# A change to a kernel

A Trainium2 kernel in raw Bass. Each change is traced through the code before it is run; then its result is given, and at the end why.

## The inputs

The reference program's inputs, by name, type and shape:

~~~text
x: float32 [16, 128, 1024]
ctx_4096: float32 [16, 128, 1024]
g_xattn: float32 [2]
g_ffn: float32 [2]
L0_xattn_Wq: float32 [128, 128]
L0_xattn_bq: float32 [128]
L0_xattn_Wk: float32 [128, 128]
L0_xattn_bk: float32 [128]
L0_xattn_Wv: float32 [128, 128]
L0_xattn_bv: float32 [128]
L0_xattn_Wo: float32 [128, 128]
L0_xattn_bo: float32 [128]
L0_ffn_gamma: float32 [1024]
L0_ffn_beta: float32 [1024]
L0_ffn_w1: float32 [1024, 1024]
L0_ffn_b1: float32 [1024]
L0_ffn_w3: float32 [1024, 1024]
L0_ffn_b3: float32 [1024]
L1_xattn_Wq: float32 [1024, 1024]
L1_xattn_bq: float32 [1024]
L1_xattn_Wk: float32 [1024, 1024]
L1_xattn_bk: float32 [1024]
L1_xattn_Wv: float32 [1024, 1024]
L1_xattn_bv: float32 [1024]
L1_xattn_interference: float32 [16, 4, 4]
L1_xattn_amp: float32 [1]
L1_xattn_Wo: float32 [1024, 1024]
L1_xattn_bo: float32 [1024]
L1_ffn_gate_w: float32 [2752, 1024]
L1_ffn_up_w: float32 [2752, 1024]
L1_ffn_down_w: float32 [1024, 2752]
L1_ffn_gate_a: float32 [16, 1024]
L1_ffn_gate_b: float32 [2752, 16]
L1_ffn_up_a: float32 [16, 1024]
L1_ffn_up_b: float32 [2752, 16]
L1_ffn_down_a: float32 [16, 2752]
L1_ffn_down_b: float32 [1024, 16]
~~~

## The kernel

This version passes the check below. Parts that the changes do not touch are left out, as marked.

~~~python
from contextlib import ExitStack
import concourse.bass as bass
from concourse import mybir
F32 = mybir.dt.float32
F32R = mybir.dt.float32r
BF16 = mybir.dt.bfloat16
I32 = mybir.dt.int32
ALU = mybir.AluOpType
ACT = mybir.ActivationFunctionType
AX = mybir.AxisListType
P = 128
B = 16
D = 1024
NK = D // P
# ... lines 15 to 19 left out
    def sb(self, name, shape, dt=F32):
        return self.ctx.enter_context(self.nc.sbuf_tensor(f"{self.tag}_{name}", shape, dt))
    def ps(self, name, shape, dt=F32):
        return self.ctx.enter_context(self.nc.psum_tensor(f"{self.tag}_{name}", shape, dt))
    def sem(self, name):
        return self.nc.alloc_semaphore(name=f"{self.tag}_{name}")
# ... lines 26 to 29 left out
def wait_apart(eng, settled, *waits):
    waits = [(sem, value if isinstance(value, int) else eng.to_reg(value)) for sem, value in waits]
    eng.wait_ge(settled, 1)
    for sem, value in waits:
        eng.wait_ge(sem, value)
def window_attention(nc, x_in, ctx_in, gates, wq, wk, wv, wo, bq, bk, bv, bo, x_out):
    H, W = 8, 16
    HD = P // H
    G, NG = 32, P // 32
# ... lines 39 to 43 left out
    XS = 5
# ... lines 45 to 47 left out
        cond = s.sb("cond", [P, 2, D])
# ... lines 49 to 51 left out
        vt = s.sb("vt", [P, NK, P])
# ... lines 53 to 56 left out
        on = s.sb("on", [P, D])
# ... lines 58 to 60 left out
        bias = s.sb("bias", [P, 4])
# ... lines 62 to 64 left out
        ident = s.sb("ident", [P, P])
# ... lines 66 to 75 left out
        mx = s.sb("mx", [P, NK * H])
# ... lines 77 to 85 left out
        S = {n: s.sem(n) for n in names}
        xl = [s.sem(f"xl{i}") for i in range(XS)]
# ... lines 88 to 106 left out
            def store(b):
                sp.wait_ge(S["res"], b + 1)
                sp.dma_start(x_out[b], y[:, :]).then_inc(S["out"], 16)
            def store_values(n):
                sp.wait_ge(S["sbv"], 2 * n + 2)
                if n >= 2:
                    sp.wait_ge(vld[n % 2], 16 * H * (n // 2))
                sp.dma_start(vs[n % 2, PAD:PAD + D, :].rearrange("(k p) c -> p k c", p=P), vt[:, :, :]).then_inc(S["vst"], 16)
# ... lines 115 to 288 left out
                dve.tensor_reduce(mx[:, :], scu, AX.X, ALU.max).then_inc(S["mx"], 1)
            def shift(n):
                dve.wait_ge(S["mx"], n + 1)
                dve.tensor_tensor(scu, scu, mx[:, :].unsqueeze(2).to_broadcast([P, NK * H, W]), ALU.subtract).then_inc(S["sub"], 1)
# ... lines 293 to 303 left out
            def result(b):
                dve.wait_ge(S["wo"], b + 1)
                past(dve, "out", 16 * b)
                dve.scalar_tensor_tensor(out=y[:, :], in0=pvp[:, :], scalar=bias[:, 3:4],
                                         in1=x[:, b % XS, :], op0=ALU.add, op1=ALU.add).then_inc(S["res"], 1)
# ... lines 309 to 420 left out
def layer_norm_steps(nc, dve, S, n, src, st, mv, rstd_ready, tag=""):
# ... lines 422 to 428 left out
def quantized_ffn_queries(nc, x_in, gates, gamma, beta, w1, b1, w3, b3, x_out, wq_in, bq, mixing, amp, q_out):
    QMAX = 127.0
    MAGIC = 1.5 * 2 ** 23
    M = mixing.shape[2]
    NW = 2 * NK
    with ExitStack() as ctx:
# ... lines 435 to 437 left out
        rows = s.sb("rows", [P, 4, D])
        qwh = s.sb("qwh", [P, NK, NK, P], F32R)
        qwl = s.sb("qwl", [P, NK, NK, P], F32R)
        xt = [s.sb(f"xt{i}", [P, 2, NK, 2 * P], F32R) for i in range(2)]
# ... lines 442 to 453 left out
        ident = s.sb("ident", [P, P])
        identb = s.sb("identb", [P, P], BF16)
        ones = s.sb("ones", [P, P])
        diag = s.sb("diag", [P, 2, P])
        gm = s.sb("gm", [P, P // M, M])
        mt = s.sb("mt", [P, NK, M])
        am = s.sb("am", [P, 2])
        braw = s.sb("braw", [P, NK])
        bmix = s.sb("bmix", [P, NK])
# ... lines 463 to 473 left out
        raw = [xn, h, u, r, v]
        NR = len(raw)
        mix = y[:, :].rearrange("p (k g m) -> p k g m", k=NK, m=M)
# ... lines 477 to 481 left out
        gps = s.ps("gps", [P, 2, 512])
# ... lines 483 to 487 left out
        S = {n: s.sem(n) for n in names}
        qo = [s.sem(f"qo{i}") for i in range(2)]
        wld = [s.sem(f"wld{i}") for i in range(NR)]
        qld = [s.sem(f"qld{i}") for i in range(4)]
# ... lines 492 to 508 left out
            def store(b):
                sp.wait_ge(S["res"], b + 1)
                sp.dma_start(x_out[b], y[:, :]).then_inc(S["out"], 16)
            def store_queries(c, m):
                sp.wait_ge(S["ge"], NK * c + 2 * m + 2)
                sp.dma_start(q_out.rearrange("b p n t -> p b n t")[:, 2 * c:2 * c + 2, 2 * m:2 * m + 2, :],
                             yq[m % 2][:, :, :, :]).then_inc(qo[m % 2], 16)
# ... lines 516 to 571 left out
            pool.tensor_copy(identb[:, :], ident[:, :]).then_inc(S["c1"], 1)
# ... lines 573 to 592 left out
            def weights(n):
                i, ob = n // NK, n % NK
                act.wait_ge(S["wt"], n + 1)
                act.copy(wt[:, i, :, P * ob:P * ob + P], tb[:, :, :]).then_inc(S["wte"], 1)
                act.wait_ge(S["dg"], n + 1)
                if i:
                    act.activation(swb[:, 1, P * ob:P * ob + P], sbc[:, n % 2, :], ACT.Copy, scale=g[:, 1:2]).then_inc(S["swb"], 1)
                else:
                    act.copy(swb[:, 0, P * ob:P * ob + P], sbc[:, n % 2, :]).then_inc(S["swb"], 1)
# ... lines 602 to 707 left out
                dve.tensor_tensor(qwl[:, n, :, :], wps[:, :, :], qwh[:, n, :, :], ALU.subtract).then_inc(S["ql"], 1)
            def mixer():
                dve.wait_ge(S["mixl"], 48)
                dve.tensor_scalar(am[:, 1:2], am[:, 0:1], 0.1, None, ALU.mult).then_inc(S["am"], 1)
                dve.wait_ge(S["am"], 1)
                dve.tensor_scalar(mt[:, :, :], mt[:, :, :], am[:, 1:2], None, ALU.mult).then_inc(S["mt"], 1)
# ... lines 714 to 718 left out
                dve.tensor_tensor(mixf, mixf, ident[:, :].unsqueeze(1).to_broadcast([P, NK, P]), ALU.add).then_inc(S["mix"], 1)
# ... lines 720 to 739 left out
                dve.tensor_tensor(x[:, n % 4, :], x[:, n % 4, :], rows[:, 3, :], ALU.add).then_inc(S["xb"], 1)
# ... lines 741 to 769 left out
            def result(n):
                dve.wait_ge(S["mm2"], n + 1)
                dve.wait_ge(S["out"], 16 * n)
                dve.scalar_tensor_tensor(out=y[:, :], in0=ps2[:, :], scalar=sv[:, 0:1], in1=swb[:, 1, :],
                                         op0=ALU.mult, op1=ALU.mult).then_inc(S["t2"], 1)
                dve.wait_ge(S["t2"], n + 1)
                dve.wait_ge(S["xb"], n + 1)
                dve.tensor_tensor(y[:, :], y[:, :], x[:, n % 4, :], ALU.add).then_inc(S["res"], 1)
# ... lines 778 to 852 left out
        def _(pe):
# ... lines 854 to 858 left out
            def weights(n):
                pe.wait_ge(S["wq"], n + 1)
                pe.wait_ge(S["wte"], n)
                turn(xq).then_inc(S["wt"], 1)
                pe.wait_ge(S["dge"], n + 1)
                pe.wait_ge(S["swb"], n)
                pe.matmul(sbc[:, n % 2, :], ones[:, :], diag[:, n % 2, :], start=True, stop=True).then_inc(S["dg"], 1)
# ... lines 866 to 947 left out
                queries(B // 2 - 2, n)
            for a in range(2):
                turn_y(B - 1, a)
# ... lines 951 to 957 stand in the diff
    def flat(rows):
        return rows.rearrange("r n -> (r n)").rearrange("(p c) -> p c", p=P)
    NB = w.shape[0] // P
    M = mixing.shape[2]
    NC = TOK // 512
    with ExitStack() as ctx:
        s = Scope(nc, ctx, tag)
        xh = s.sb("xh", [P, NK, TOK], F32R)
        xl = s.sb("xl", [P, NK, TOK], F32R)
        wraw = early["wraw"]
# ... lines 968 to 974 stand in the diff
        ident = s.sb("ident", [P, P])
        am = s.sb("am", [P, 2])
        braw = s.sb("braw", [P, NB])
# ... lines 978 to 983 stand in the diff
        bps = gps[:, 0, 0:NB]
# ... lines 985 to 994 stand in the diff
            sp.dma_start(am[:, 0:1], everywhere(amp, P)).then_inc(S["consts"], 16)
            sp.dma_start(braw[:, :], bias).then_inc(S["consts"], 16)
            def load_x(n):
                if n >= 2:
                    sp.wait_ge(S["xt"], n - 1)
                sp.dma_start(x[:, n % 2, :], x_in[n]).then_inc(xld[n % 2], 16)
            def load_w(n, i):
                sp.dma_start(wraw[i][:, :], w.rearrange("(o p) n -> o p n", p=P)[n]).then_inc(S["wld"], 16)
            load_x(0)
            load_x(1)
            load_w(0, 0)
            for n in range(2, 8):
                load_x(n)
            sp.wait_ge(S["wld"], 16)
# ... lines 1009 to 1036 stand in the diff
            pool.memset(ident[:, :], 0.0).then_inc(S["c1"], 1)
            pool.wait_ge(S["c1"], 1)
            pool.affine_select(out=ident[:, :], in_=ident[:, :], compare_op=ALU.not_equal, fill=1.0, base=0,
                               pattern=[[-1, P]], channel_multiplier=1)
            pool.affine_select(out=gm[:, :, :], in_=gm[:, :, :], compare_op=ALU.is_ge, fill=0.0, base=0,
                               pattern=[[-M, P // M], [0, M]], channel_multiplier=1).then_inc(S["c1"], 1)
# ... lines 1043 to 1048 stand in the diff
                act.dma_start(factors[:, at:at + width], flat(a)).then_inc(S["factors"], 16)
            def high(c):
                for n in range(4 * c, 4 * c + 4):
                    act.wait_ge(S["xt"], n + 1)
                    act.copy(xh[:, :, P * n:P * n + P], turned(n).rearrange("p (k t) -> p k t", t=P)).then_inc(S["xth"], 1)
            def weights(n, i):
                act.wait_ge(S["wp"], n + 1)
# ... lines 1056 to 1069 stand in the diff
            act.copy(bmix[:, :], bps).then_inc(S["bm"], 1)
            act.wait_ge(S["bm"], 1)
            for c in range(NC):
                if c + 1 < NC:
                    high(c + 1)
                if c == 2:
# ... lines 1076 to 1093 stand in the diff
            dve.wait_ge(S["c1"], 3)
            dve.tensor_scalar(am[:, 1:2], am[:, 0:1], 0.1, None, ALU.mult).then_inc(S["am"], 1)
            dve.wait_ge(S["am"], 1)
            dve.tensor_scalar(mt[:, :, :], mt[:, :, :], am[:, 1:2], None, ALU.mult).then_inc(S["mt"], 1)
            dve.wait_ge(S["mt"], 1)
            for k in range(NK):
                dve.tensor_tensor(mix[:, k, :, :], gm[:, :, :], mt[:, k, :].unsqueeze(1).to_broadcast([P, P // M, M]),
                                  ALU.mult).then_inc(S["mg"], 1)
            dve.wait_ge(S["mg"], NK)
            dve.tensor_tensor(mix[:, :, :, :].rearrange("p k g m -> p k (g m)"), mix[:, :, :, :].rearrange("p k g m -> p k (g m)"),
                              ident[:, :].unsqueeze(1).to_broadcast([P, NK, P]), ALU.add).then_inc(S["mix"], 1)
            def rest(c):
                for n in range(4 * c, 4 * c + 4):
                    dve.wait_ge(S["xth"], n + 1)
                    dve.tensor_tensor(xl[:, :, P * n:P * n + P], turned(n).rearrange("p (k t) -> p k t", t=P),
                                      xh[:, :, P * n:P * n + P], ALU.subtract).then_inc(S["xtl"], 1)
# ... lines 1110 to 1125 stand in the diff
            def turn(n):
                pe.wait_ge(xld[n % 2], 16 * (n // 2) + 16)
                if n >= 2:
                    pe.wait_ge(S["xtl"], n - 1 if n < 13 else n)
                for k in range(NK):
                    m = pe.transpose(turned(n)[:, P * k:P * k + P], x[:, n % 2, P * k:P * k + P], ident[:, :])
                m.then_inc(S["xt"], 1)
            def weights(n, i):
                pe.wait_ge(S["wld"], 16 * n + 16)
                pe.wait_ge(S["wl"], n)
                for k in range(NK):
# ... lines 1137 to 1143 stand in the diff
                    if first:
                        pe.wait_ge(S["xtl"], 4 * c + 4)
                        if c == 0:
# ... lines 1147 to 1152 stand in the diff
                        if first and c < NC - 1 and k % 2 == 0:
                            turn(4 * c + 4 + k // 2)
                        for a, (l, r) in enumerate(((wh, xh), (wh, xl), (wl, xh))):
                            m = pe.matmul(gps[:, c, :], l[i][:, k, :], r[:, k, 512 * c:512 * c + 512],
                                          start=(k == 0 and a == 0), stop=(k == NK - 1 and a == 2))
                    m.then_inc(S["g"], 1)
# ... lines 1159 to 1161 left out
            pe.wait_ge(S["mix"], 1)
            weights(0, 0)
            turn(3)
            for n in range(NB):
# ... lines 1166 to 1188 stand in the diff
    VW = 32
    SCALE = HD ** -0.5
    TURN, ATTEND, BACK = 2, 3, 4
    EVENTS = list("SSSSSSOSWSV")
    RING = len(EVENTS)
    WO_AT = {2: 4, 3: 5, 6: 6, 7: 7}
    with ExitStack() as ctx:
# ... lines 1196 to 1206 stand in the diff
        on = [s.sb(f"on{i}", [P, D]) for i in range(2)]
        oh = s.sb("oh", [P, NK, P], F32R)
        ol = s.sb("ol", [P, NK, P], F32R)
        x, xb, y, yn = early["wo"]
        st = s.sb("st", [P, 2, 6])
        mv = s.sb("mv", [P, 2])
        half = s.sb("half", [P, 1])
        rstd = s.sb("rstd", [P, 1])
# ... lines 1215 to 1221 stand in the diff
        tps = s.ps("tps", [P, U, P])
# ... lines 1223 to 1231 stand in the diff
                c, out = 0, []
                for ev in EVENTS:
                    if not (first and ev in "OW") and not (last and ev == "V"):
# ... lines 1235 to 1237 left out
            before = [("V", 0, 1)] if first else [(ev, c, 1) for ev, c, _ in events(False, False)]
            own = events(first, last)
            every = before + own
            for k, (ev, c, _) in enumerate(own):
                at = k + len(before) - 2
# ... lines 1243 to 1256 left out
        LAST = RING - 1
        def batches(eng, body):
# ... lines 1259 to 1261 left out
            with eng.Fori(1, (B - 2) // 2) as j:
                body(2 * j + 1, 1, False, False)
                body(2 * j + 2, 0, False, False)
            body(B - 1, 1, False, True)
        def lagging(b, c, lag):
# ... lines 1267 to 1283 stand in the diff
            sp.wait_ge(S["wowl"], 5)
            sp.dma_start(x[:, :], x_in[0]).then_inc(S["xl"], 16)
# ... lines 1286 to 1344 stand in the diff
                pool.wait_ge(S["aggr"], 2 * n + 2)
                pool.tensor_tensor(rstd[:, :], mv[:, 1:2], half[:, :], ALU.pow).then_inc(S["rstd"], 1)
            def residual(n):
                pool.wait_ge(S["xl"], 16 * n + 16)
                pool.wait_ge(S["gbo"], 1)
                if isinstance(n, int) and n == 0:
                    pool.wait_ge(S["wowl"], NK)
                pool.wait_ge(S["res"], n)
                pool.tensor_tensor(xb[:, :], x[:, :], gbo[:, :], ALU.add).then_inc(S["xb"], 1)
# ... lines 1354 to 1358 left out
        def _(act):
# ... lines 1360 to 1377 left out
            def body(b, par, first, last):
                for ev, c, k, holder in schedule(first, last):
# ... lines 1380 to 1393 left out
                    if ev == "O":
                        act.wait_ge(S["ov"], b)
                        act.copy(oh[:, :, :], ring[:, slot_of(par == 0, k), :, :]).then_inc(S["oh"], 1)
            batches(act, body)
# ... lines 1398 to 1401 left out
                evac_pv(n - NK + k - ATTEND, k - ATTEND)
            act.wait_ge(S["ov"], B)
            act.copy(oh[:, :, :], ring[:, LAST % 2, :, :]).then_inc(S["oh"], 1)
# ... lines 1405 to 1411 stand in the diff
                                         in1=woh[:, k, :], op0=ALU.mult, op1=ALU.subtract).then_inc(S["wowl"], 1)
            for k in range(4):
                wo_low(k)
            dve.wait_ge(S["ones"], 4)
            def values(par, sl, n):
                dve.wait_ge(S["vt"], n + 1)
                if not isinstance(n, int) or n >= 2:
                    dve.wait_ge(S["pv"], NK * (n - 1))
# ... lines 1420 to 1437 left out
                dve.tensor_tensor(ol[:, :, :], ring[:, sl, :, :], oh[:, :, :], ALU.subtract).then_inc(S["ol"], 1)
            def result(n, sl):
                dve.wait_ge(S["w"], n + 1)
                dve.wait_ge(S["xb"], n + 1)
                dve.wait_ge(S["out"], 16 * n)
                dve.tensor_tensor(y[:, :], rflat[:, sl, :], xb[:, :], ALU.add).then_inc(S["res"], 1)
# ... lines 1444 to 1447 left out
            def body(b, par, first, last):
                for ev, c, k, holder in schedule(first, last):
                    sl = slot_of(par == 0, k)
# ... lines 1451 to 1453 left out
                        dve.tensor_reduce(mx[:, c % 2, :], ring[:, sl, :, :], AX.X, ALU.max).then_inc(S["mx"], 1)
# ... lines 1455 to 1480 left out
            result(B - 1, (LAST + 1) % 2)
            dve.wait_ge(S["res"], B)
            norm_rows(B - 1)
        @block.tensor
# ... lines 1485 to 1502 stand in the diff
                pe.wait_ge(S["te"], i)
                for u in range(U):
                    m = pe.transpose(tps[:, u, :], e[:, c % 4, u, :], ident[:, :])
                m.then_inc(S["t"], 1)
            def attend(i, par, c, b):
                if c == 0:
                    pe.wait_ge(S["vaf"], b + 1)
                pe.wait_ge(S["te"], i + 1)
                pe.wait_ge(S["pve"], i)
# ... lines 1512 to 1536 left out
            def body(b, par, first, last):
                for ev, c, k, holder in schedule(first, last):
                    sl = slot_of(par == 0, k)
# ... lines 1540 to 1569 left out
def swiglu_ffn(nc, x_in, norm_in, gates, gate_wt, up_wt, down_wt, gate_a, up_a, gate_b, up_b, down_a, down_b, out):
    HID = gate_wt.shape[1]
    NF = -(-HID // P)
    LAST = NF - 1
    REST = HID - LAST * P
    NC = TOK // 512
# ... lines 1576 to 1582 left out
    with ExitStack() as ctx:
        s = Scope(nc, ctx, "g")
        base = -(-nc.sbuf_base // 32) * 32
        ctx.enter_context(nc.sbuf_tensor("g_arena", [P, LAST * SLOT + D], F32R))
        def at(name, slot, shape):
# ... lines 1588 to 1592 left out
        sl = [at(f"sl{i}", 21 + i * 0.1875, [P, 3, P]) for i in range(2)]
# ... lines 1594 to 1597 left out
        raw = [s.sb(f"raw{m}", [P, D]) for m in range(3)]
        act_out = s.sb("act_out", [P, 2, 512])
        xb = [s.sb(f"xb{i}", [P, D]) for i in range(2)]
        h = s.sb("h", [P, RING, 2, 256], F32R)
        ident = s.sb("ident", [P, P])
        g = s.sb("g", [P, 2])
        sg, hf = act_out[:, 0, :], act_out[:, 1, :]
        res = [xb[0][:, :], xb[1][:, :], raw[0][:, :], act_out[:, :, :].rearrange("p a n -> p (a n)")]
        ps = s.ps("ps", [P, 8, 512])
        gps = ps[:, 0:4, :].rearrange("p (b m) n -> p b m n", m=2)
# ... lines 1608 to 1610 left out
        BANK = (4, 6, 0, 2)
# ... lines 1612 to 1615 left out
        S = {n: s.sem(n) for n in names}
        xld = [s.sem(f"xld{i}") for i in range(10)]
        wld = [s.sem(f"wld{m}") for m in range(3)]
# ... lines 1619 to 1628 left out
        def parts(f, m):
# ... lines 1630 to 1811 left out
                pool.tensor_tensor(wt[m][i][:, 1, :], raw[m][:, :], wt[m][i][:, 0, :], ALU.subtract).then_inc(S["wl"], 1)
            low(0, 0, 0)
            low(0, 0, 1)
            def step(f, i):
                if is_last(f):
                    return
                low(f + 1, 1 - i, 0)
                if isinstance(f, int) and f == NF - 4:
                    pool.wait_ge(S["wp"], merged(f + 1, 0) + 1)
                    pool.memset(sl[1][0:UP, 0, REST:P].bitcast(F32), 0.0).then_inc(S["zl"], 1)
                if not is_last(f + 1):
                    low(f + 1, 1 - i, 1)
# ... lines 1824 to 1877 left out
            def step(f, i):
                for c in range(NC):
                    if isinstance(f, int) and f == 0 and c < NC - 1:
                        for n in range(TC * c + TC + 1, min(TC * c + 2 * TC + 1, NT)):
                            high_x(n)
                    gated(f, i, c)
                    if c < 2 and not is_last(f) and not (c and is_last(f + 1)):
                        high(f + 1, 1 - i, c)
                    if is_last(f):
                        for k in range(2 * c, 2 * c + 2):
                            high_down(k)
# ... lines 1889 to 1892 left out
        def _(dve):
# ... lines 1894 to 1913 left out
            def gated(f, i, c):
# ... lines 1915 to 1919 left out
                else:
                    src, rows = gps[:, c % 2, 1, :], slice(0, P)
# ... lines 1922 to 1924 left out
                to = h[rows, 2 * (c % 2):2 * (c % 2) + 2, :, :]
# ... lines 1926 to 1936 left out
            def step(f, i):
                for c in range(NC):
                    if isinstance(f, int) and f == 0 and c < NC - 1:
                        for n in range(TC * c + TC + 1, min(TC * c + 2 * TC + 1, NT)):
                            low_x(n)
                    gated(f, i, c)
                    if c < 3 and not is_last(f) and not (c == 1 and is_last(f + 1)):
                        merge(f + 1, c)
                    if is_last(f):
                        for k in range(2 * c, 2 * c + 2):
                            low_down(k)
# ... lines 1948 to 1950 left out
            def result(q, t):
                n = TC * q + t
                dve.wait_ge(S["pd"], NP * q + NP - 1 + t // 2)
                dve.wait_ge(rld[t], 16 * q + 16)
                dve.tensor_tensor(res[t], ps[:, BANK[t]:BANK[t] + 2, :].rearrange("p a n -> p (a n)"), res[t],
                                  ALU.add).then_inc(S["res"], 1)
# ... lines 1957 to 1960 left out
        def _(pe):
            pe.wait_ge(S["c1"], 2)
            def turn(n):
                src, done, value = place(n)
# ... lines 1965 to 2007 left out
            def step(f, i):
                first = isinstance(f, int) and f == 0
                for c in range(NC):
                    n = NC * f + c
                    if first:
                        pe.wait_ge(S["xtl"], TC * c + TC)
                    if c == 0:
                        pe.wait_ge(S["wl"], parts(f, 0) + 1 if first or is_last(f) else parts(f, 1) + 1)
                    if not (first and c < 2):
                        pe.wait_ge(S["hf"], n - 1)
                    w = product(f, i, c, 0)
                    if first and c == 0:
                        pe.wait_ge(S["wl"], parts(f, 1) + 1)
                    if not is_last(f):
                        w = product(f, i, c, 1)
                    w.then_inc(S["gu"], 1)
                    if c < 3 and not is_last(f) and not (c == 1 and (is_last(f + 1) or together(f + 1))):
                        merge(f + 1, 1 - i, c)
            blocks(pe, step)
            def down_piece(q, p, tile):
# ... lines 2028 to 2031 left out
                for t in (0, 1) if p % 2 == 0 else (2, 3):
# ... lines 2033 to 2041 left out
                    cols = slice(P * (t % 2), P * (t % 2) + P)
                    for o in range(2):
                        os = slice(512 * o, 512 * o + 512)
                        to = ps[:, BANK[t] + o, :]
# ... lines 2046 to 2058 left out
def gated_decoder(nc, a, out):
    def scratch(name, shape):
        return nc.dram_tensor(name, shape, F32, kind="Internal").ap()
    x1, x2, x3 = (scratch(f"x{i}", (B, P, D)) for i in (1, 2, 3))
    x3n = scratch("x3n", (B, P, D))
    x, cond = a["x"], a["ctx_4096"]
    w = {n: a[f"L0_xattn_{n}"] for n in ("Wq", "Wk", "Wv", "Wo", "bq", "bk", "bv", "bo")}
    window_attention(nc, x, cond, a["g_xattn"], w["Wq"], w["Wk"], w["Wv"], w["Wo"],
# ... lines 2067 to 2073 stand in the diff
    rank, hid = a["L1_ffn_down_a"].shape
    names = ("gate_a", "up_a", "down_a", "gate_b", "up_b", "down_b")
    factors = [a["L1_ffn_" + n] for n in names]
# ... lines 2077 to 2085 stand in the diff
def kernel(**inputs):
    import numpy as _np
    import concourse.bacc as _bacc
    from concourse import mybir as _mybir
    from concourse.bass_utils import run_bass_kernel_spmd as _run
    v = {name: _np.asarray(value) for name, value in inputs.items()}
    for name in ["L0_xattn_W" + n for n in "qkvo"] + ["L1_xattn_Wo"] + ["L1_ffn_" + n for n in
# ... lines 2093 to 2100 left out
    mixing = v["L1_xattn_interference"].reshape(heads // per, per, 1, lanes, lanes).transpose(1, 2, 3, 0, 4)
# ... lines 2102 to 2113 left out
~~~

## The check

Each version is built for the chip and then run in the instruction-level simulator with its race detector on. The run must end, and the outputs must be finite and agree with the reference within bounds. A version can fail by a data race, a semaphore race, a deadlock, NaN or inf, wrong values, a read of memory that it has not written, or a refusal by the build. The simulator fills memory that was never written with NaN and refuses most reads of bytes that still belong to an earlier tile. The race detector takes semaphore waits and drains, with what follows from them, as order. Queue order serves between TensorE's matmuls and transposes, except in the row-tile case below; on another engine it does not order a compute instruction's write after an earlier compute instruction's read, whatever the distance. It also counts as data races, when nothing orders them, two engines on one PSUM bank and 32-partition quadrant, reads included; two matmuls from different row tiles of one tiling mode into one bank and quadrant; and two Pool instructions in which different Q7 cores both read or both write the same 16 partitions, the cores being counted from each operand's start partition. A wait on an engine's compute instruction covers its earlier compute instructions. Most reads of SBUF or PSUM bytes last written under another tensor's name are refused, padding included.

## Change 1, to the kernel above

~~~diff
--- before.py
+++ after.py
@@ -951,7 +951,8 @@
             for n in range(NK):
                 queries(B // 2 - 1, n)
 TOK = B * P
-def projections(nc, tag, x_in, w, bias, mixing, amp, out, left, right, out_left, out_right, early, E, gates, wot, q_in):
+COPIES = ((0, 0, 1), (0, 1, 0))
+def projections(nc, tag, x_in, w, bias, mixing, amp, q_in, qk, values, left, right, out_left, out_right, early, E, gates, wot):
     jobs = [(a, o, (0, 1, 0)) for a, o in zip(left, out_left)] + [(a, o, (0, 0, 1)) for a, o in zip(right, out_right)]
     widths = [a.shape[0] * a.shape[1] // P for a, _, _ in jobs]
     starts = [sum(widths[:n]) for n in range(len(jobs))]
@@ -968,7 +969,7 @@
         wh = [s.sb(f"wh{i}", [P, NK, P], F32R) for i in range(2)]
         wl = [s.sb(f"wl{i}", [P, NK, P], F32R) for i in range(2)]
         x = early["x"]
-        y = s.sb("y", [P, 2, TOK])
+        y = s.sb("y", [P, 4, TOK // 2])
         mt = s.sb("mt", [P, NK, M])
         mix = s.sb("mix", [P, NK, P // M, M])
         gm = s.sb("gm", [P, P // M, M])
@@ -978,6 +979,7 @@
         bmix = s.sb("bmix", [P, NB])
         factors = early["factors"][:, 0:sum(widths)]
         parts = s.sb("parts", [P, 2, sum(widths)], F32R)
+        qs = parts[:, :, 0:D]
         wps = s.ps("wps", [P, NK, P])
         gps = s.ps("gps", [P, NC, 512])
         tps2 = s.ps("tps", [P, D])
@@ -985,10 +987,24 @@
         def turned(n):
             return tps2[:, :] if n % 2 or n >= 12 else gps[:, 2:4, :].rearrange("p c n -> p (c n)")
         xld = [s.sem(f"xld{i}") for i in range(2)]
-        names = ("consts c1 am mt mg mix xt xth xtl wld wp wh wl bp bm g ge out "
-                 "factors high low stacks").split()
+        names = ("consts c1 am mt mg mix xt xth xtl wld wp wh wl bp bm g ge gl out "
+                 "factors high low stacks qld qh ql qst").split()
         S = {n: s.sem(n) for n in names}
+        kst = [s.sem(f"kst{i}") for i in range(2)]
+        KST = 16 * 2 * len(COPIES[1])
+        QST = 16 * 2 * len(COPIES[0])
         block = ctx.enter_context(nc.Block())
+        def middle_blocks(eng, step):
+            with eng.Fori(0, NK // 2 - 1) as j:
+                for i in range(2):
+                    step(2 * j + 1 + i, 1 - i, True, ((2 * j + i, i),))
+            step(NK - 1, 1, True, ((NK - 2, 0), (NK - 1, 1)))
+            step(NK, 0, False, ((NK, 0), (NK + 1, 1)))
+            with eng.Fori(NK // 2, NB // 2 - 2) as j:
+                for i in range(2):
+                    step(2 * j + 1 + i, 1 - i, False, ((2 * j + 2 + i, i),))
+            step(NB - 3, 1, False, ((NB - 2, 0),))
+            step(NB - 2, 0, False, ((NB - 1, 1),))
         @block.sync
         def _(sp):
             sp.dma_start(mt[:, :, :], mixing).then_inc(S["consts"], 16)
@@ -1009,28 +1025,65 @@
             load_w(1, 1)
             for n in range(8, B):
                 load_x(n)
-            def store(n, i):
-                wait_apart(sp, S["c1"], (S["ge"], NC * n + NC), (S["out"], 16 * n))
-                sp.dma_start(out.rearrange("b p n t -> n p b t")[n],
-                             y[:, i, :].rearrange("p (b t) -> p b t", t=P)).then_inc(S["out"], 16)
-            with sp.Fori(0, NB // 2 - 1) as j:
-                for i in range(2):
-                    wait_apart(sp, S["c1"], (S["wld"], 32 * j + 16 * i + 32), (S["wp"], 2 * j + i + 1))
-                    load_w(2 * j + 2 + i, i)
-                    store(2 * j + i, i)
+            def store_keys(n, h):
+                wait_apart(sp, S["c1"], (S["gl"], NC * n + 2 * h + 2))
+                for j, part in enumerate(COPIES[1]):
+                    for a in range(2):
+                        to = qk[B // 2 * h:B // 2 * h + B // 2].rearrange("b n w a j r t -> n w a j r b t")
+                        sp.dma_start(to[n, 1, a, j], y[64 * a:64 * a + 64, 2 * h + part, :].rearrange("p (b t) -> p b t", t=P)
+                                     ).then_inc(kst[h], 16)
+            def store_values(n, i):
+                if isinstance(n, int):
+                    sp.wait_ge(S["ge"], NC * n + NC)
+                    if n > NK:
+                        sp.wait_ge(S["out"], 16 * (n - NK))
+                else:
+                    wait_apart(sp, S["c1"], (S["ge"], NC * n + NC), (S["out"], 16 * (n - NK)))
+                sp.dma_start(values.rearrange("b p n t -> n p b t")[n - NK],
+                             y[:, 2 * i:2 * i + 2, :].rearrange("p h (b t) -> p (h b) t", t=P)).then_inc(S["out"], 16)
+            def load_queries(b, i):
+                sp.dma_start(x[:, i, :], q_in[b]).then_inc(S["qld"], 16)
+            def store_queries(b, i):
+                wait_apart(sp, S["c1"], (S["ql"], b + 1))
+                for j, part in enumerate(COPIES[0]):
+                    for a in range(2):
+                        to = qk.rearrange("b n w a j r t -> b w a j r n t")
+                        sp.dma_start(to[b, 0, a, j], qs[64 * a:64 * a + 64, part, :].bitcast(F32).rearrange("p (n t) -> p n t", t=P)
+                                     ).then_inc(S["qst"], 16)
+            def step(n, i, key, batches):
+                if not isinstance(n, int) or n + 2 < NB:
+                    wait_apart(sp, S["c1"], (S["wld"], 16 * n + 32), (S["wp"], n + 1))
+                    load_w(n + 2, i)
+                for b, at in batches[0:1]:
+                    load_queries(b, at)
+                if key:
+                    store_keys(n, 0)
+                for b, at in batches[0:1]:
+                    store_queries(b, at)
+                for b, at in batches[1:]:
+                    load_queries(b, at)
+                if key:
+                    store_keys(n, 1)
+                for b, at in batches[1:]:
+                    store_queries(b, at)
+                if not key:
+                    store_values(n, i)
+            step(0, 0, True, ())
             sp.wait_ge(S["xt"], B)
+            middle_blocks(sp, step)
             sp.wait_ge(S["wp"], NB)
-            sp.wait_ge(S["low"], 1)
+            sp.wait_ge(S["ql"], B)
             sp.dma_start(early["g"][:, 0:1], everywhere(gates[1:2], P)).then_inc(E["g"], 16)
-            sp.dma_start(early["q"], q_in[0]).then_inc(E["ql"], 16)
-            sp.wait_ge(S["out"], 16 * NK)
-            sp.dma_start(early["kv"][:, 0:NK, :], out[0][:, 0:NK, :]).then_inc(E["k0"], 16)
+            for h in range(2):
+                sp.wait_ge(kst[h], KST * NK)
+            sp.wait_ge(S["qst"], QST * B)
+            stacked_loads(sp, early["qk"], qk, 0, 0, E["qk0"])
             for k in range(4):
                 sp.dma_start(early["wo"][k][:, :], wot.rearrange("(k p) n -> k p n", p=P)[k]).then_inc(E[f"wo{k}"], 16)
-            store(NB - 2, 0)
-            store(NB - 1, 1)
-            sp.wait_ge(S["out"], 16 * NB)
-            sp.dma_start(early["kv"][:, NK:2 * NK, :], out[0][:, NK:2 * NK, :]).then_inc(E["kvl"], 16)
+            store_values(NB - 1, 1)
+            sp.wait_ge(S["out"], 16 * NK)
+            sp.wait_ge(S["stacks"], 16 * 3 * len(jobs))
+            sp.dma_start(early["v"], values[0]).then_inc(E["vl"], 16)
         @block.gpsimd
         def _(pool):
             pool.memset(gm[:, :, :], 1.0)
@@ -1043,6 +1096,11 @@
             pool.wait_ge(S["c1"], 2)
             pool.affine_select(out=gm[:, :, :], in_=gm[:, :, :], compare_op=ALU.is_ge, fill=0.0, base=M - 1,
                                pattern=[[M, P // M], [0, M]], channel_multiplier=-1).then_inc(S["c1"], 1)
+            def step(n, i, key, batches):
+                for b, at in batches:
+                    pool.wait_ge(S["qh"], b + 1)
+                    pool.tensor_tensor(qs[:, 1, :], x[:, at, :], qs[:, 0, :], ALU.subtract).then_inc(S["ql"], 1)
+            middle_blocks(pool, step)
         @block.scalar
         def _(act):
             for (a, _, _), at, width in zip(jobs, starts, widths):
@@ -1056,14 +1114,36 @@
                 if not isinstance(n, int) or n >= 2:
                     act.wait_ge(S["g"], NC * (n - 1))
                 act.copy(wh[i][:, :, :], wps[:, :, :]).then_inc(S["wh"], 1)
-            def result(n, i, c):
-                slot_free = [(S["out"], 16 * (n - 1))] if c == 0 and not (isinstance(n, int) and n < 2) else []
-                wait_apart(act, S["c1"], (S["g"], NC * n + c + 1), *slot_free)
-                act.activation(y[:, i, bass.ts(c, 512)], gps[:, c, :], ACT.Identity,
+            def key_result(n, c):
+                if c % 2 == 0 and not (isinstance(n, int) and n == 0):
+                    act.wait_ge(kst[c // 2], KST * n)
+                act.wait_ge(S["g"], NC * n + c + 1)
+                act.activation(y[:, c // 2 * 2, bass.ts(c % 2, 512)].bitcast(F32R), gps[:, c, :], ACT.Identity,
                                bias=bmix[:, bass.ts(n, 1)]).then_inc(S["ge"], 1)
-            def results(n, i):
+            def value_result(n, i, c):
+                if c == 0:
+                    if isinstance(n, int) and n < NK + 2:
+                        act.wait_ge(kst[i], KST * NK)
+                    else:
+                        act.wait_ge(S["out"], 16 * (n - NK - 1))
+                act.wait_ge(S["g"], NC * n + c + 1)
+                act.activation(y[:, 2 * i + c // 2, bass.ts(c % 2, 512)], gps[:, c, :], ACT.Identity,
+                               bias=bmix[:, bass.ts(n, 1)]).then_inc(S["ge"], 1)
+            def query_high(b, at):
+                act.wait_ge(S["qld"], 16 * b + 16)
+                if not (isinstance(b, int) and b == 0):
+                    act.wait_ge(S["qst"], QST * b)
+                act.copy(qs[:, 0, :], x[:, at, :]).then_inc(S["qh"], 1)
+            def step(n, i, key, batches):
+                if not isinstance(n, int) or n + 1 < NB:
+                    weights(n + 1, 1 - i)
                 for c in range(NC):
-                    result(n, i, c)
+                    if key:
+                        key_result(n, c)
+                    else:
+                        value_result(n, i, c)
+                    if c % 2 and c // 2 < len(batches):
+                        query_high(*batches[c // 2])
             high(0)
             weights(0, 0)
             act.wait_ge(S["bp"], 1)
@@ -1076,18 +1156,15 @@
                     weights(1, 1)
                     act.wait_ge(S["factors"], 16 * len(jobs))
                     act.copy(parts[:, 0, :], factors[:, :]).then_inc(S["high"], 1)
-                result(0, 0, c)
+                key_result(0, c)
             act.wait_ge(S["low"], 1)
             for (a, o, which), at, width in zip(jobs, starts, widths):
                 R = a.shape[0]
                 for i, part in enumerate(which):
                     act.dma_start(flat(o[R * i:R * i + R, :]), parts[:, part, at:at + width].bitcast(F32)).then_inc(S["stacks"], 16)
-            with act.Fori(0, NB // 2 - 1) as j:
-                for i in range(2):
-                    weights(2 * j + 2 + i, i)
-                    results(2 * j + 1 + i, 1 - i)
-            results(NB - 1, 1)
             act.wait_ge(S["stacks"], 16 * 3 * len(jobs))
+            middle_blocks(act, step)
+            step(NB - 1, 1, False, ())
         @block.vector
         def _(dve):
             dve.wait_ge(S["consts"], 48)
@@ -1110,16 +1187,27 @@
             def weights(n, i):
                 dve.wait_ge(S["wh"], n + 1)
                 dve.tensor_tensor(wl[i][:, :, :], wps[:, :, :], wh[i][:, :, :], ALU.subtract).then_inc(S["wl"], 1)
+            def key_rest(n, c):
+                dve.wait_ge(S["ge"], NC * n + c + 1)
+                cols = bass.ts(c % 2, 512)
+                dve.scalar_tensor_tensor(out=y[:, c // 2 * 2 + 1, cols].bitcast(F32R), in0=gps[:, c, :], scalar=bmix[:, bass.ts(n, 1)],
+                                         in1=y[:, c // 2 * 2, cols], op0=ALU.add, op1=ALU.subtract).then_inc(S["gl"], 1)
+            def step(n, i, key, batches):
+                weights(n + 1, 1 - i)
+                for c in range(NC):
+                    if key:
+                        key_rest(n, c)
             rest(0)
             weights(0, 0)
             for c in range(1, NC):
                 rest(c)
-            weights(1, 1)
+                if c == 2:
+                    weights(1, 1)
+                key_rest(0, c - 1)
+            key_rest(0, NC - 1)
             dve.wait_ge(S["high"], 1)
             dve.tensor_tensor(parts[:, 1, :], factors[:, :], parts[:, 0, :], ALU.subtract).then_inc(S["low"], 1)
-            with dve.Fori(1, NB // 2) as j:
-                for i in range(2):
-                    weights(2 * j + i, i)
+            middle_blocks(dve, step)
         @block.tensor
         def _(pe):
             pe.wait_ge(S["c1"], 3)
@@ -1137,7 +1225,7 @@
                     m = pe.matmul(wps[:, k, :], wraw[i][:, P * k:P * k + P],
                                   mix[:, n % NK, :, :].rearrange("p g m -> p (g m)"), start=True, stop=True)
                 m.then_inc(S["wp"], 1)
-            def products(n, i):
+            def products(n, i, key):
                 first = isinstance(n, int) and n == 0
                 pe.wait_ge(S["wl"], n + 1)
                 for c in range(NC):
@@ -1147,6 +1235,8 @@
                             pe.wait_ge(S["bm"], 1)
                         if c == 2:
                             weights(1, 1)
+                    elif key or isinstance(n, int) and n == NK:
+                        pe.wait_ge(S["gl"], NC * n + c - (NC - 1))
                     else:
                         pe.wait_ge(S["ge"], NC * n + c - (NC - 1))
                     for k in range(NK):
@@ -1166,23 +1256,27 @@
                 m = pe.matmul(bps[:, n:n + 1], mix[:, n % NK, :, :].rearrange("p g m -> p (g m)"), braw[:, n:n + 1],
                               start=True, stop=True)
             m.then_inc(S["bp"], 1)
-            products(0, 0)
-            with pe.Fori(0, NB // 2 - 1) as j:
-                for i in range(2):
-                    weights(2 * j + 2 + i, i)
-                    products(2 * j + 1 + i, 1 - i)
-            products(NB - 1, 1)
+            def step(n, i, key, batches):
+                weights(n + 1, 1 - i)
+                products(n, i, key)
+            products(0, 0, True)
+            middle_blocks(pe, step)
+            products(NB - 1, 1, False)
+def stacked_loads(sp, tile, qk, b, r, done):
+    for a in range(2):
+        src = qk.rearrange("b (r n) w a j (d m) t -> b r a (j d) (n w) (m t)", n=2, m=4)
+        sp.dma_start(tile[64 * a:64 * a + 48].rearrange("p n w t -> p (n w) t").bitcast(F32), src[b, r, a]).then_inc(done, 16)
 def lane_tiles(nc, ctx, columns):
     s = Scope(nc, ctx, "early")
     rows = s.sb("x", [P, 2, D])
     raw = [s.sb(f"wraw{i}", [P, D]) for i in range(2)]
     factors = s.sb("factors", [P, max(columns, D)])
-    tiles = {"x": rows, "wraw": raw, "factors": factors, "kv": s.sb("kv", [P, 2 * NK, P]), "g": s.sb("g", [P, 2]),
-             "q": factors[:, 0:D].rearrange("p (k t) -> p k t", t=P),
+    tiles = {"x": rows, "wraw": raw, "factors": factors, "qk": s.sb("qk", [P, 2, 2, 4 * P], F32R), "g": s.sb("g", [P, 2]),
+             "v": factors[:, 0:D].rearrange("p (k t) -> p k t", t=P),
              "wo": [rows[:, 0, :], rows[:, 1, :], raw[0], raw[1]]}
-    sems = {n: s.sem(n) for n in "g ql k0 kvl wo0 wo1 wo2 wo3".split()}
+    sems = {n: s.sem(n) for n in "g qk0 vl wo0 wo1 wo2 wo3".split()}
     return tiles, sems
-def lane_attention(nc, early, E, q_in, kv_in, x_in, wot, bo, x_out, norm_out):
+def lane_attention(nc, early, E, qk_in, v_in, x_in, wot, bo, x_out, norm_out):
     U = 8
     HD = P // U
     M = 4
@@ -1196,11 +1290,9 @@
         s = Scope(nc, ctx, "a")
         woh = s.sb("woh", [P, NK, D], F32R)
         wol = s.sb("wol", [P, NK, D], F32R)
-        q = [early["q"], s.sb("q1", [P, NK, P])]
-        kv = [early["kv"], s.sb("kv1", [P, 2 * NK, P])]
+        qk = [early["qk"]] + [s.sb(f"qk{r}", [P, 2, 2, M * P], F32R) for r in range(1, 4)]
+        v = [early["v"], s.sb("v1", [P, NK, P])]
         va = [s.sb(f"va{i}", [P, NK * U, VW]) for i in range(2)]
-        km = s.sb("km", [P, 2, M, P])
-        um = s.sb("um", [P, M])
         e = s.sb("e", [P, 4, U, P])
         pt = s.sb("pt", [P, 2, U, P])
         ou = [s.sb(f"ou{i}", [P, 2, P]) for i in range(2)]
@@ -1215,7 +1307,6 @@
         gbo = s.sb("gbo", [P, D])
         g = early["g"]
         ident = s.sb("ident", [P, P])
-        um1 = s.sb("um1", [P, 2, 16, M])
         mx = s.sb("mx", [P, 2, U])
         rs = s.sb("rs", [P, 2, U])
         ring = s.ps("ring", [P, 2, U, P])
@@ -1223,9 +1314,10 @@
         vps = s.ps("vps", [P, 512])
         ops = s.ps("ops", [P, 512])
         rflat = ring[:, :, :, :].rearrange("p s u t -> p s (u t)")
-        names = ("consts c1 um gate gbo wow wowl ones km s vt ov w mx sub ex t te pv pve ot rcp on oh ol vaf xl xb res "
+        names = ("consts c1 gate gbo wow wowl ones s vt ov w mx sub ex t te pv pve ot rcp on oh ol vaf xl xb res "
                  "out stats aggr rstd yn ynout").split()
-        S = {n: s.sem(n) for n in names} | {"ql": E["ql"], "kvl": E["kvl"]}
+        S = {n: s.sem(n) for n in names} | {"vl": E["vl"]}
+        qkl = [E["qk0"]] + [s.sem(f"qkl{r}") for r in range(1, 4)]
         block = ctx.enter_context(nc.Block())
         def schedule(first, last):
             def events(first, last):
@@ -1267,17 +1359,20 @@
             return (8 * b + c - lag, b, c - lag) if c >= lag else (8 * b + c - lag, b - 1, c - lag + NK)
         @block.sync
         def _(sp):
-            def load(b, par):
-                sp.dma_start(kv[par][:, :, :], kv_in[b]).then_inc(S["kvl"], 16)
-                sp.dma_start(q[par][:, :, :], q_in[b]).then_inc(S["ql"], 16)
+            def load_values(b, par):
+                sp.dma_start(v[par][:, :, :], v_in[b]).then_inc(S["vl"], 16)
+            def load_stacked(b, r):
+                sp.wait_ge(S["s"], NK * b - NK + 2 * r + 2)
+                stacked_loads(sp, qk[r], qk_in, b, r, qkl[r])
             def load_wo(k):
                 sp.wait_ge(S["wowl"], k - 3)
                 sp.dma_start(early["wo"][k % 4][:, :], wot.rearrange("(k p) n -> k p n", p=P)[k]).then_inc(E[f"wo{k % 4}"], 16)
+            for r in range(1, 4):
+                stacked_loads(sp, qk[r], qk_in, 0, r, qkl[r])
             load_wo(4)
             load_wo(5)
-            sp.wait_ge(S["kvl"], 16)
-            sp.wait_ge(S["ql"], 16)
-            load(1, 1)
+            sp.wait_ge(S["vl"], 16)
+            load_values(1, 1)
             load_wo(6)
             load_wo(7)
             sp.dma_start(gbo[:, :], everywhere(bo, P)).then_inc(S["consts"], 16)
@@ -1286,59 +1381,56 @@
             def store_norm(n):
                 sp.wait_ge(S["yn"], n + 1)
                 sp.dma_start(norm_out[n], yn[:, :]).then_inc(S["ynout"], 16)
+            def load_rows(n):
+                sp.wait_ge(S["xb"], n)
+                sp.dma_start(x[:, :], x_in[n]).then_inc(S["xl"], 16)
+            def store_rows(n):
+                sp.wait_ge(S["res"], n + 1)
+                sp.dma_start(x_out[n], y[:, :]).then_inc(S["out"], 16)
             def batch(b, par):
-                sp.wait_ge(S["kvl"], 16 * b + 32)
-                sp.wait_ge(S["ql"], 16 * b + 32)
-                sp.wait_ge(S["t"], NK * b + NK)
-                load(b + 2, par)
-                sp.wait_ge(S["xb"], b + 1)
-                sp.dma_start(x[:, :], x_in[b + 1]).then_inc(S["xl"], 16)
-                if not isinstance(b, int) or b:
-                    store_norm(b - 1)
-                sp.wait_ge(S["res"], b + 1)
-                sp.dma_start(x_out[b], y[:, :]).then_inc(S["out"], 16)
+                on = not isinstance(b, int)
+                if on or b + 1 < B:
+                    load_stacked(b + 1, 0)
+                if on or b + 2 < B:
+                    sp.wait_ge(S["vl"], 16 * b + 32)
+                    sp.wait_ge(S["vt"], b + 1)
+                    load_values(b + 2, par)
+                if on or b >= 1:
+                    load_rows(b)
+                for r in range(1, 3):
+                    if on or b + 1 < B:
+                        load_stacked(b + 1, r)
+                if on or b >= 2:
+                    store_norm(b - 2)
+                if on or b + 1 < B:
+                    load_stacked(b + 1, 3)
+                if on or b >= 1:
+                    store_rows(b - 1)
             batch(0, 0)
             batch(1, 1)
             with sp.Fori(1, (B - 2) // 2) as j:
                 for par in range(2):
                     batch(2 * j + par, par)
             for b in (B - 2, B - 1):
-                if b == B - 2:
-                    sp.wait_ge(S["xb"], b + 1)
-                    sp.dma_start(x[:, :], x_in[b + 1]).then_inc(S["xl"], 16)
-                store_norm(b - 1)
-                sp.wait_ge(S["res"], b + 1)
-                sp.dma_start(x_out[b], y[:, :]).then_inc(S["out"], 16)
+                batch(b, b % 2)
+            store_norm(B - 2)
+            store_rows(B - 1)
             store_norm(B - 1)
             sp.wait_ge(S["out"], 16 * B)
             sp.wait_ge(S["ynout"], 16 * B)
         @block.gpsimd
         def _(pool):
             pool.memset(half[:, :], -0.5)
-            pool.memset(um1[:, :, :, :], 1.0)
             pool.memset(ident[:, :], 0.0).then_inc(S["c1"], 1)
             pool.wait_ge(S["c1"], 1)
             pool.affine_select(out=ident[:, :], in_=ident[:, :], compare_op=ALU.not_equal, fill=1.0, base=0,
-                               pattern=[[-1, P]], channel_multiplier=1)
-            pool.affine_select(out=um1[:, :, :, :], in_=um1[:, :, :, :], compare_op=ALU.is_equal, fill=0.0, base=0,
-                               pattern=[[-64, 2], [-M, 16], [-1, M]], channel_multiplier=1).then_inc(S["c1"], 1)
+                               pattern=[[-1, P]], channel_multiplier=1).then_inc(S["c1"], 1)
             for i in range(2):
                 pool.memset(va[i][:, :, HD + 1:VW], 0.0).then_inc(S["ones"], 1)
                 pool.memset(va[i][:, :, HD:HD + 1], 1.0).then_inc(S["ones"], 1)
-            pool.wait_ge(S["um"], 1)
             def body(b, par, first, last):
-                if first:
-                    pool.wait_ge(E["k0"], 16)
-                else:
-                    pool.wait_ge(S["kvl"], 16 * b + 16)
-                for c in range(NK):
-                    i = NK * b + c
-                    if not (first and c < 2):
-                        pool.wait_ge(S["s"], i - 1)
-                    pool.tensor_tensor(km[:, c % 2, :, :], um[:, :].unsqueeze(2).to_broadcast([P, M, P]),
-                                       kv[par][:, c, :].unsqueeze(1).to_broadcast([P, M, P]), ALU.mult).then_inc(S["km"], 1)
-                    if c == 1 and not first:
-                        residual(b - 1)
+                if not first:
+                    residual(b - 1)
                 if not isinstance(b, int) or b >= 2:
                     power(b - 2)
             def power(n):
@@ -1405,7 +1497,6 @@
         @block.vector
         def _(dve):
             dve.wait_ge(S["c1"], 2)
-            dve.tensor_reduce(um[:, :], um1[:, :, :, :].rearrange("p a d m -> p m (a d)"), AX.X, ALU.add).then_inc(S["um"], 1)
             def wo_low(k):
                 dve.wait_ge(S["wow"], k + 1)
                 dve.scalar_tensor_tensor(out=wol[:, k, :], in0=early["wo"][k % 4][:, :], scalar=g[:, 1:2],
@@ -1485,18 +1576,19 @@
         def _(pe):
             pe.wait_ge(S["c1"], 2)
             def values(par, sl, b):
-                pe.wait_ge(S["kvl"], 16 * b + 16)
+                pe.wait_ge(S["vl"], 16 * b + 16)
                 for c in range(NK):
-                    m = pe.transpose(ring[:, sl, c, :], kv[par][:, NK + c, :], ident[:, :])
+                    m = pe.transpose(ring[:, sl, c, :], v[par][:, c, :], ident[:, :])
                 m.then_inc(S["vt"], 1)
             def scores(b, par, c, sl):
-                pe.wait_ge(S["km"], NK * b + c + 1)
-                if c == 0:
-                    pe.wait_ge(S["ql"], 16 * b + 16)
-                for a in range(2):
-                    rows = slice(64 * a, 64 * a + 64)
-                    m = pe.matmul(rflat[:, sl, 512 * a:512 * a + 512], q[par][rows, c, :],
-                                  km[rows, c % 2, :, :].rearrange("p m t -> p (m t)"), start=True, stop=True)
+                if c % 2 == 0:
+                    pe.wait_ge(qkl[c // 2], 32 * b + 32)
+                tile = qk[c // 2]
+                for h in range(M):
+                    for a in range(2):
+                        rows = slice(64 * a, 64 * a + 3 * HD)
+                        m = pe.matmul(ring[:, sl, M * a + h, :], tile[rows, c % 2, 0, P * h:P * h + P],
+                                      tile[rows, c % 2, 1, P * h:P * h + P], start=True, stop=True)
                 m.then_inc(S["s"], 1)
             def turn(i, c):
                 pe.wait_ge(S["ex"], i + 1)
@@ -2067,7 +2159,8 @@
                      w["bq"], w["bk"], w["bv"], w["bo"], x1)
     f = {n: a[f"L0_ffn_{n}"] for n in ("gamma", "beta", "w1", "b1", "w3", "b3")}
     q = scratch("q", (B, P, NK, P))
-    kv = scratch("kv", (B, P, 2 * NK, P))
+    qk = scratch("qk", (B, NK, 2, 2, 3, 64, P))
+    v = scratch("v", (B, P, NK, P))
     mixing, amp = a["L1_xattn_interference"], a["L1_xattn_amp"]
     quantized_ffn_queries(nc, x1, a["g_ffn"], f["gamma"], f["beta"], f["w1"], f["b1"], f["w3"], f["b3"], x2,
                           a["L1_xattn_Wq"], a["L1_xattn_bq"], mixing, amp, q)
@@ -2077,9 +2170,9 @@
     stacks = [scratch(n + "_stack", (3 * rank, f.shape[1])) for n, f in zip(names, factors)]
     with ExitStack() as ctx:
         tiles, sems = lane_tiles(nc, ctx, sum(f.shape[0] * f.shape[1] // P for f in factors))
-        projections(nc, "kv", cond, a["L1_xattn_Wkv"], a["L1_xattn_bkv"], mixing, amp, kv,
-                    factors[:3], factors[3:], stacks[:3], stacks[3:], tiles, sems, a["g_xattn"], a["L1_xattn_Wo"], q)
-        lane_attention(nc, tiles, sems, q, kv, x2, a["L1_xattn_Wo"], a["L1_xattn_bo"], x3, x3n)
+        projections(nc, "kv", cond, a["L1_xattn_Wkv"], a["L1_xattn_bkv"], mixing, amp, q, qk, v,
+                    factors[:3], factors[3:], stacks[:3], stacks[3:], tiles, sems, a["g_xattn"], a["L1_xattn_Wo"])
+        lane_attention(nc, tiles, sems, qk, v, x2, a["L1_xattn_Wo"], a["L1_xattn_bo"], x3, x3n)
     gate_a, up_a, down_a, gate_b, up_b, down_b = stacks
     swiglu_ffn(nc, x3, x3n, a["g_ffn"], a["L1_ffn_gate_w"], a["L1_ffn_up_w"], a["L1_ffn_down_w"],
                gate_a, up_a, gate_b, up_b, down_a, down_b, out)
~~~

### Trace

1. Hunks in diff order.
 - Signature: `COPIES` added; `projections` now takes `q_in`, `qk` and `values`.
 - `y` becomes [P, 4, 1024], the same bytes as before. `qs` aliases the first D columns of `parts`.
 - Semaphores `gl qld qh ql qst` and `kst[0..1]` are added. KST = QST = 16·2·3 = 96. `middle_blocks` drives steps 1 to 14.
 - SP: `store_keys`, `store_values`, `load_queries`, `store_queries`, `step`, and a new tail.
 - Pool: `ql` subtractions. ACT: `key_result`, `value_result`, `query_high`, `step`.
 - DVE: `key_rest`, `step`, and a reordered prologue. PE: `products(n, i, key)` waits on `gl` for keys.
 - `stacked_loads` and the early tiles `qk` and `v`. `lane_attention`: `km`/`um` removed, scores contract 48 stacked rows, SP batch order rebuilt.
 - `gated_decoder`: scratch `qk` and `v`, changed calls.

2. `middle_blocks` by hand, NK = 8, NB = 16.
 - First loop, j = 0..2: n = 1..6 with batches 0..5, where n = 1 has i = 1 and batch (0, 0).
 - Then n = 7 takes batches 6 and 7, and n = 8 takes 8 and 9.
 - Second loop, j = 4, 5: n = 9..12 with batches 10..13. Then n = 13 takes 14 and n = 14 takes 15.
 - Each batch occurs once, slot parity equals batch parity, and weight slots are n % 2.

3. SP weight loads. Step 0 waits `wld` ≥ 32 and `wp` ≥ 1, then loads block 2 into slot 0. Step 1 waits `wld` ≥ 48 and `wp` ≥ 2, then loads block 3 into slot 1. Step 13 loads block 15 and step 14 loads none. `wp` ≥ n + 1 covers PE's reads of the slot.

4. Is `gps` freed before reuse?
 - PE step 1, c = 0 waits `gl` ≥ 1, which is `key_rest(0, 0)`. That instruction waited on `ge` first, so both readers are done.
 - Step 8 waits `gl` ≥ 29 + c, and eight key steps of four give 32. Step 9 waits `ge` ≥ 33 + c.
 - Banks are freed by the right counter on each side of the key/value boundary.

5. The DVE prologue is reordered, so it is run against ACT and PE. The DVE order is now `rest(0)`, `weights(0, 0)`, then for c = 1: `rest(1)`, `key_rest(0, 0)`; for c = 2: `rest(2)`, `weights(1, 1)`, `key_rest(0, 1)`; for c = 3: `rest(3)`, `key_rest(0, 2)`. The old order ran `rest(1)` to `rest(3)` before `weights(1, 1)`.
 - c = 1: `key_rest(0, 0)` needs `ge` ≥ 1. ACT does `high(1)` and then `key_result(0, 0)`, which needs `g` ≥ 1.
 - PE's c = 0 block turns rows 4..7. `turn(7)` needs `xtl` ≥ 6, which `rest(1)` supplies. This stage moves.
 - PE c = 1 turns 8..11. `turn(10)` needs `xtl` ≥ 9, from `rest(2)`, which follows `key_rest(0, 0)`. That one needs only PE's finished c = 0 block. This stage moves too.

6. The c = 2 stage: can `weights(1, 1)` on DVE be satisfied where it now stands?
 - It begins with `dve.wait_ge(S["wh"], n + 1)`, so `wh` ≥ 2. When it is reached, `rest(0)` to `rest(2)` have raised `xtl` to exactly 12.
 - The second `wh` increment is ACT's `weights(1, 1)`, under `if c == 2:`. In that trip `high(c + 1)`, i.e. `high(3)`, comes first in program order.
 - `high(3)` runs n = 12..15 with `act.wait_ge(S["xt"], n + 1)`, so it needs `xt` up to 16.
 - Those transposes are PE's `turn(4 * c + 4 + k // 2)` at c = 2: `turn(12)` to `turn(15)`.

7. `turn` waits `pe.wait_ge(S["xtl"], n - 1 if n < 13 else n)`.
 - `turn(12)` needs `xtl` ≥ 11, which is met, and `xt` becomes 13. ACT copies row 12 and `xth` becomes 13.
 - `turn(13)` needs `xtl` ≥ 13, since from 12 on every `turned(n)` uses the one `tps2` tile.
 - The thirteenth `xtl` comes only from `rest(3)` with n = 12, whose `xth` ≥ 13 is available.
 - `rest(3)` stands after `weights(1, 1)` in the DVE stream, and DVE is strict FIFO as the Trainium skill's TensorE page states.

8. Could something else break this cycle?
 - PE at c = 2 passes `xtl` ≥ 12 and its own `weights(1, 1)`, which needs only `wld` ≥ 32 and `wl` ≥ 1. It reaches `turn(13)` and stops.
 - ACT's earlier `wh` count is 1, from `weights(0, 0)`; its loop-body weights come after the prologue. No other engine increments `wh` or `xtl` in the printed lines.
 - The loop is closed: DVE waits for `wh` 2, ACT waits for `xt` 14, PE waits for `xtl` 13, DVE has not reached `rest(3)`. It depends on no timing.

9. Remaining places, briefly.
 - `stacked_loads`: j stride 8192 equals 16 times the d stride 512, so (j d) merges to 48 rows; (n w) merges to 4 and (m t) is 512. It matches `tile[64a:64a+48]`.
 - Row 4d + m is head lane m, agreeing with the old mask p mod 4. The products are high·high, high·low and low·high.
 - Score matmuls from row tiles at 0 and 64 write `M * a + h`, so a = 0 fills one 2 KiB bank and a = 1 the next. Row tiles never meet in one bank, and the unread partitions 48..63 and 112..127 are outside `rows`.
 - `load_queries` copies q_in[b], shaped [128, 8, 128], into `x[:, i, :]`, shaped [128, 1024]. Element counts agree; whether the builder wants equal shapes is not stated in the Trainium skill, so nothing rests on it.
 - Removing `um` leaves DVE's `c1` ≥ 2 wait, and Pool still raises `c1` twice.

10. Weighing. The prologue cycle of steps 6 to 8 is met in the first block of the projection phase, on every schedule, before any new score or store matters. The only competing question is the DMA shape, which the printed lines leave open. The forecast is a deadlock among DVE, ACT and PE at DVE's moved `weights(1, 1)`.

Verdict before the run: it deadlocks (chance of passing: 4 in 100).

### Result

The version deadlocked.

~~~text
DeadlockException: Deadlock detected!
simulate(): machine quiescent with 50 timeline(s) still parked — deadlock:
  core 0 I-10707: parked on SemWait { wait: SyncWait { sync_type: semaphore, id: 115, ant_name: Some("kv_xt"), wait_mode: sem_ge_imm, wait_value: Some(14), wait_reg: None }, receive_overhead_ns: 0 }
  core 0 I-11260: parked on SemWait { wait: SyncWait { sync_type: semaphore, id: 133, ant_name: Some("kv_qh"), wait_mode: sem_ge_reg, wait_value: None, wait_reg: Some("Pool_tmp_11257") }, receive_overhead_ns: 35 }
  core 0 I-11340: parked on SemWait { wait: SyncWait { sync_type: semaphore, id: 115, ant_name: Some("kv_xt"), wait_mode: sem_ge_imm, wait_value: Some(14), wait_reg: None }, receive_overhead_ns: 8 }
  core 0 I-11674: parked on SemWait { wait: SyncWait { sync_type: semaphore, id: 120, ant_name: Some("kv_wh"), wait_mode: sem_ge_imm, wait_value: Some(2), wait_reg: None }, receive_overhead_ns: 7 }
[cut]
~~~

## Trying a fix

Steps 6 to 8 found this cycle. `kv_wh` 2 at I-11674 is DVE's `weights(1, 1)`; `kv_xt` 14 fits both `high(3)` on ACT and `load_x(15)` on SP. PE's wait is cut. The repair must put `rest(3)` before that `weights(1, 1)`.

~~~diff
--- before.py
+++ after.py
@@ -1202,5 +1202,5 @@
             for c in range(1, NC):
                 rest(c)
-                if c == 2:
+                if c == NC - 1:
                     weights(1, 1)
                 key_rest(0, c - 1)
~~~

`rest(3)` now supplies `xtl` 13 to 16 before DVE asks for `wh` 2, so `turn(13)`, `high(3)` and ACT's `weights(1, 1)` can finish. `key_rest(0, 1)` before it needs only PE's finished c = 1 block. Space is unchanged. The main risk is hidden: block 9 comes from a `Fori`, so its `value_result` skips the `kst[1]` wait and relies on the earlier `qst` waits. The new attention order is also unrun. Chance of passing: 72 in 100.

The patched version passed the check.

The run confirms that the cycle is gone and that no second fault stops the check; it was not run on a chip. The patch cures the fault and keeps the change; only the early place of `weights(1, 1)` is given up. "The repair must put `rest(3)` before that `weights(1, 1)`" is too strict: putting ACT's `weights(1, 1)` before `high(3)` would open the cycle too (not run), since it needs `wp` ≥ 2, which PE raises before `turn(12)`. "needs only PE's finished c = 1 block" leaves out ACT: `key_rest(0, 1)` waits for `ge` ≥ 2, which ACT raises after `high(2)` and `g` ≥ 2; both of those follow from that block. Block 9's `value_result` waits only for `out` ≥ 0 where `kst[1]` was meant. Its write to `y` is still ordered after the last key stores' reads. `query_high(9, 1)` has waited for the stores of batches 7 and 8, issued after those key stores on the same queue. Both kinds of store cover 64 partitions and so spread over the same 16 engines, and in one ring a later packet's write comes after an earlier packet's read. A direct wait on `kst[1]` would not rest on this.

## Why change 1 failed

The deciding rule comes from the code: an engine that waits for an increment cannot first reach the work, later in its own stream, on which that increment depends. The Trainium skill's TensorE page calls VectorE's queue strict FIFO. Before the change, the whole `rest` loop stood ahead of `weights(1, 1)` and protected these lines. A chip would hang too, whatever the timing (not run).

The trace in hindsight. The forecast was right, and by the real cause. Steps 6 to 8 decided it, and they hold.

Recounted and holding: `xtl` 12 after `rest(2)`, the needs of 6 for `turn(7)` and 9 for `turn(10)`, the 29 + c against 32 of step 4, and the batch ranges of step 2.

Step 9 left open whether the builder takes `q_in[b]` into `x[:, i, :]`. The run reached the simulator, so the build accepted it. The trace named no second fault, and the patched version passed. It did not look at block 9, the first of the second `Fori`, where `isinstance(n, int)` is false and `value_result` takes the `out` wait in place of the `kst[1]` wait; the order there comes from the earlier `qst` waits.

To carry over. When a prologue is reordered on one engine so that a wait moves ahead of work that other engines need, follow the awaited increment back through each engine's program order with real counts, and see whether it ends at work now standing behind that wait.
